# A change to a kernel

A Trainium2 kernel in raw Bass. Each change is traced through the code before it is run; then its result is given, and at the end why.

## The inputs

From the reference program:

~~~python
kernel_name = 'mk_gnn_preln_d1_gnn_r32_7f1e64'
_drawn_inputs = setup_inputs
def setup_inputs(seed: int=0):
    np.random.seed(seed)
    _w = jnp.asarray
    def _rec_inputs():
        import jax
        import jax.numpy as jnp
        _gk = jax.random.key(seed)
        x = -0.0003929 + 0.9999 * jax.random.normal(jax.random.fold_in(_gk, 1), (512, 1024), jnp.float32)
        _s = jax.random.randint(jax.random.fold_in(_gk, 2), (4096,), 0, 512, jnp.int32)
        _d = jax.random.randint(jax.random.fold_in(_gk, 3), (4096,), 0, 512, jnp.int32)
        _loop = jnp.arange(512, dtype=jnp.int32)
        src = jnp.concatenate([_s, _d, _loop])
        dst = jnp.concatenate([_d, _s, _loop])
        _o = jnp.argsort(dst, stable=True)
        src = src[_o]
        dst = dst[_o]
        return (x, src, dst)
    x, src, dst = _rec_inputs()
    def _L0_gnn_setup():
        import jax, jax.numpy as jnp
        import numpy as np
        NH, NO = (128, 384)
        N = NH + NO
        E_HH, E_OO, E_HO = (256, 1280, 512)
        E = E_HH + E_OO + E_HO
        D = 1024
        key = jax.random.key(seed)
        ks = jax.random.split(key, 12)
        w = lambda k, s: jax.random.normal(k, s, jnp.float32) * 0.02
        return {'n_f': jax.random.normal(ks[0], (N, D), jnp.float32), 'W_hh': w(ks[1], (2 * D, D)), 'b_hh': jnp.zeros((D,), jnp.float32), 'W_oo': w(ks[2], (2 * D, D)), 'b_oo': jnp.zeros((D,), jnp.float32), 'W_ho': w(ks[3], (2 * D, D)), 'b_ho': jnp.zeros((D,), jnp.float32), 'W_a': w(ks[4], (D, 1)), 'b_a': jnp.zeros((1,), jnp.float32), 'W_hn': w(ks[5], (2 * D, D)), 'b_hn': jnp.zeros((D,), jnp.float32), 'W_on': w(ks[6], (2 * D, D)), 'b_on': jnp.zeros((D,), jnp.float32), 'edge_src': jax.random.randint(ks[7], (E,), 0, N, jnp.int32), 'edge_dst': jax.random.randint(ks[8], (E,), 0, N, jnp.int32)}
    _L0_gnn_all = _L0_gnn_setup()
    _L0_gnn_in = {k: v for k, v in _L0_gnn_all.items() if k in ('W_hh', 'b_hh', 'W_oo', 'b_oo', 'W_ho', 'b_ho', 'W_a', 'b_a', 'W_hn', 'b_hn', 'W_on', 'b_on')}
    del _L0_gnn_all
    return {'x': x, 'src': src, 'dst': dst, 'L0_gnn_W_hh': _L0_gnn_in['W_hh'], 'L0_gnn_b_hh': _L0_gnn_in['b_hh'], 'L0_gnn_W_oo': _L0_gnn_in['W_oo'], 'L0_gnn_b_oo': _L0_gnn_in['b_oo'], 'L0_gnn_W_ho': _L0_gnn_in['W_ho'], 'L0_gnn_b_ho': _L0_gnn_in['b_ho'], 'L0_gnn_W_a': _L0_gnn_in['W_a'], 'L0_gnn_b_a': _L0_gnn_in['b_a'], 'L0_gnn_W_hn': _L0_gnn_in['W_hn'], 'L0_gnn_b_hn': _L0_gnn_in['b_hn'], 'L0_gnn_W_on': _L0_gnn_in['W_on'], 'L0_gnn_b_on': _L0_gnn_in['b_on']}
def setup_inputs(seed=0):
    import zlib
    import numpy as np
    out = dict(_drawn_inputs(seed))
    spreads = {'L0_gnn_b_hh': (0.0, 2.0),
     'L0_gnn_b_oo': (0.0, 2.0),
     'L0_gnn_b_ho': (0.0, 0.8),
     'L0_gnn_b_hn': (0.0, 0.1),
     'L0_gnn_b_on': (0.0, 0.1)}
    factors = {'L0_gnn_W_hh': 8.0, 'L0_gnn_W_oo': 8.0, 'L0_gnn_W_ho': 6.667, 'L0_gnn_W_a': 6.285}
    for name, (base, spread) in spreads.items():
        noise = np.random.default_rng([zlib.crc32(name.encode()), seed]).standard_normal(out[name].shape)
        drawn = base * np.exp(spread * noise) if base else spread * noise
        out[name] = jnp.asarray(drawn.astype(out[name].dtype))
    for name, factor in factors.items():
        out[name] = (out[name] * factor).astype(out[name].dtype)
    return out
~~~

## The kernel

This version passes the check below. Parts that the changes do not touch are left out, as marked.

~~~python
import concourse.bass as bass
from concourse import mybir
from contextlib import ExitStack
P = 128
N, D = 512, 1024
NB = N // P
KT = D // P
HALF = 512
NHALF = D // HALF
E_HH, E_OO = 256, 1280
E_HO = 8704 - E_HH - E_OO
T_HH, T_OO, T_HO = E_HH // P, E_OO // P, E_HO // P
# ... lines 13 to 39 stand in the diff
    n -= T_HO
    return T_HO + OO_RUNS[n % SLOTS] + n // SLOTS
def build(nc, x, src, dst, w_chunks, biases, w_a, b_a, out):
    f32, f32r, bf16, f16 = mybir.dt.float32, mybir.dt.float32r, mybir.dt.bfloat16, mybir.dt.float16
    i32, i16 = mybir.dt.int32, mybir.dt.int16
    ALU = mybir.AluOpType
    ACT = mybir.ActivationFunctionType
    AX = mybir.AxisListType
    def dram(name, shape):
        return nc.dram_tensor(name, shape, f32, kind="Internal").ap()
    h_dram = dram("h_dram", (N, D))
    node_tab = {"ho": (dram("p_ho", (N, D)), dram("q_ho", (N, D))),
                "oo": (dram("p_oo", (N, D)), dram("q_oo", (N, D)))}
    pair_tab = {k: dram(f"pairs_{k}", (N * N, 1)) for k in ("ho", "oo", "hh")}
    with ExitStack() as ctx:
        def sb(name, shape, dt):
            return ctx.enter_context(nc.sbuf_tensor(name, shape, dt))
        def shared(*specs):
            got = []
            for spec in specs[:-1]:
                with nc.sbuf_tensor(*spec) as t:
                    got.append(t)
            return got + [sb(*specs[-1])]
        def sem(name):
            return ctx.enter_context(nc.semaphore(name))
        h_t = sb("h_t", [P, 2, KT, N], f32r)
        g_raw, raw = shared(("g_raw", [P, RAW, KC, HALF], f32r), ("raw", [P, RAW, KC, HALF], f32))
# ... lines 67 to 86 stand in the diff
        att_hi, att_lo = att_t[:, 1], att_t[:, 0]
        wa = sb("wa", [P, D], f32)
        ba = sb("ba", [P, 1], f32)
        ident = sb("ident", [P, P], f32)
        warm = sb("warm", [P, 1], f32)
        node_row = sb("node_row", [P, N], f16)
        i_src = sb("i_src", [P, T_ALL], i32)
        i_dst = sb("i_dst", [P, T_ALL], i32)
        f_src = sb("f_src", [P, T_ALL], f32)
        step_at = sb("step_at", [P, T_ALL], f32)
        f_dst = sb("f_dst", [P, T_ALL], f32)
        dst_block = sb("dst_block", [P, 2, T_ALL], i32)
        dst_at = sb("dst_at", [P, 2, T_ALL], f32)
# ... lines 100 to 104 left out
        logit_half = sb("logit_half", [P, NHALF, T_HH], f32)
        logit_hh = sb("logit_hh", [P, T_HH], f32)
# ... lines 107 to 111 left out
        edge_p, edge_q = gath[:, 0], gath[:, 1]
        x_sb = gath[:, 0]
        tab_sb = [stage[:, 0], gath[:, 0, 0:2, :].rearrange("p a (b n) -> p (a b) n", n=N), stage[:, 1]]
        att = gath[:, 1, 2:4, :].rearrange("p a (b n) -> p (a b) n", n=N)
        bank = [ctx.enter_context(nc.psum_tensor(f"bank{i}", [P, HALF], f32)) for i in range(8)]
        s_x = [sem(f"x_landed{b}") for b in range(NB)]
        s_idx, s_const, s_bias, s_tabs = sem("indices_landed"), sem("constants_landed"), sem("bias_landed"), sem("pair_tables_cleared")
        s_warm = sem("warm_ready")
# ... lines 120 to 126 stand in the diff
        s_pst, s_qst = sem("p_stored"), sem("q_stored")
        s_steps, s_diff = sem("src_steps_ready"), sem("counts_ready")
        s_one, s_oused, s_cev = sem("onehot_ready"), sem("onehot_used"), sem("counts_evacuated")
        s_prow = [sem(f"p_rows_landed{i}") for i in range(SLOTS)]
        s_qrow = [sem(f"q_rows_landed{i}") for i in range(SLOTS)]
        s_esum, s_logit, s_scat = sem("edge_summed"), sem("logit_ready"), sem("logits_scattered")
        s_node = sem("node_row_ready")
        s_hhlog, s_hhscat = sem("hh_logits_ready"), sem("hh_scattered")
        s_hhev, s_hhhalf = sem("hh_evacuated"), sem("hh_half_logits")
        s_weighed, s_esums = sem("early_exps_weighed"), sem("early_exps_summed")
        s_part = sem("partial_ready")
        s_xre, s_ghi, s_glo = sem("x_reloaded"), sem("g_hi_ready"), sem("g_lo_ready")
        s_tab = [sem(f"table_loaded_{kind}") for kind in pair_tab]
        s_peak, s_exp, s_att, s_attr = sem("peak_ready"), sem("exp_ready"), sem("att_ready"), sem("att_transposed")
        s_athi, s_atlo = sem("att_hi"), sem("att_lo")
        s_fin, s_out, s_stored = sem("product_ready"), sem("out_ready"), sem("out_stored")
        s_dve = sem("vector_step")
# ... lines 144 to 147 left out
        def _(sp):
            for b in range(NB):
                sp.dma_start(x_sb[:, b], x[b * P:(b + 1) * P, :]).then_inc(s_x[b], 16)
            for c in range(2):
                sp.dma_start(raw[:, c], w_chunks[c]).then_inc(s_raw[c], 16)
# ... lines 153 to 156 left out
            for c in range(2, RAW):
                sp.dma_start(raw[:, c], w_chunks[c]).then_inc(s_raw[c], 16)
            sp.dma_start(wa[:, :], w_a.to_broadcast((P, D))).then_inc(s_const, 16)
            sp.dma_start(ba[:, :], b_a.to_broadcast((P, 1))).then_inc(s_const, 16)
            for n in range(2):
                sp.dma_start(bias[:, n], biases[n:n + 1, :].to_broadcast((P, D))).then_inc(s_bias, 16)
            sp.wait_ge(s_h, NB)
            sp.dma_start(blocks(h_dram), h_sb[:, :, :]).then_inc(s_hd, 16)
# ... lines 165 to 168 left out
            for c in range(RAW, CHUNKS):
                sp.wait_ge(s_wused, c - RAW + 1)
                sp.dma_start(raw[:, c % RAW], w_chunks[c]).then_inc(s_raw[c % RAW], 16)
            for n in range(NB * NHALF):
                b, half = ORDER[n // NHALF], n % NHALF
                sp.wait_ge(s_out, n + 1)
                sp.dma_start(out[b * P:(b + 1) * P, half * HALF:(half + 1) * HALF],
                             partial[:, b, half * HALF:(half + 1) * HALF]).then_inc(s_stored, 16)
            sp.wait_ge(s_stored, 16 * NB * NHALF)
        @block.scalar
        def _(act):
# ... lines 180 to 183 left out
                nc.scalar.activation(rstd[:, 1, b:b + 1], rstd[:, 0, b:b + 1], ACT.Sqrt).then_inc(s_std, 1)
            for b in range(NB):
                if b % 2 == 0:
                    std(b)
                    std(b + 1)
                act.wait_ge(s_norm, b // 2 + 1)
                nc.scalar.activation(h_sb[:, b], x_sb[:, b], ACT.Relu, bias=rstd[:, 3, b:b + 1],
                                     scale=rstd[:, 2, b:b + 1]).then_inc(s_h, 1)
# ... lines 192 to 201 stand in the diff
                    nc.scalar.activation(h_t[:, 0, k], bank[k][:, :], ACT.Copy).then_inc(s_thi, 1)
            split_hi(0, (0,))
            transposed_hi(0)
            split_hi(0, (1,))
            transposed_hi(KT // 2)
            act.sem_inc(s_qev, 1)
            def store_half(tab, half, side):
                act.dma_start(blocks(tab)[:, :, half * HALF:(half + 1) * HALF], stage[:, side]
                              ).then_inc((s_pst, s_qst)[side], 16)
            def store_p(n, kind):
                act.wait_ge(s_pev, n + 2)
                store_half(node_tab[kind][0], n % 2, 0)
            def evacuate_q(n, kind):
                act.wait_ge(s_wused, 4 * (n + 1))
                if n:
                    act.wait_ge(s_qst, 16 * n)
# ... lines 218 to 221 left out
                i.then_inc(s_qev, 1)
                act.wait_ge(s_qev, n + 2)
                store_half(node_tab[kind][1], n % 2, 1)
            for c in range(1, 4):
                split_hi(c)
            store_p(0, "ho")
            split_hi(4)
            evacuate_q(0, "ho")
            split_hi(5)
            split_hi(6)
            split_hi(7)
            store_p(1, "ho")
# ... lines 234 to 286 stand in the diff
            for c in range(28, 36):
                split_hi(c)
            def g_hi(q):
                act.wait_ge(s_wused, PH_G + 2 * q + 2)
                if q == 1:
                    act.wait_ge(s_part, 2)
                for b in range(NB):
                    i = nc.scalar.activation(g_split[q][0][:, b], bank[4 * (q % 2) + b][:, :], ACT.Copy)
                i.then_inc(s_ghi, 1)
            def exps(kind, ready, bias_at, order=range(NB)):
                act.wait_ge(s_peak, ready)
                for b in order:
                    nc.scalar.activation(tab_sb[kind][:, b], tab_sb[kind][:, b], ACT.Exp,
                                         bias=peak[:, bias_at, b:b + 1]).then_inc(s_exp, 1)
# ... lines 301 to 313 left out
            act.wait_ge(s_wused, CHUNKS)
            for half in range(NHALF):
                act.dma_start(x_again[:, half], blocks(x)[:, :, half * HALF:(half + 1) * HALF]).then_inc(s_xre, 16)
            for n, b in enumerate(ORDER):
                act.wait_ge(s_attr, n + 1)
                nc.scalar.activation(att_hi[:, b], bank[b][:, :], ACT.Copy).then_inc(s_athi, 1)
        @block.vector
        def _(dve):
            steps = [0]
            def step(i):
                steps[0] += 1
                i.then_inc(s_dve, 1)
                dve.wait_ge(s_dve, steps[0])
            def variance(b):
# ... lines 328 to 332 left out
                nc.vector.tensor_scalar(rstd[:, 0, b:b + 1], mv[:, b, 1:2], EPS, None, ALU.add).then_inc(s_var, 1)
            for b in range(0, NB, 2):
# ... lines 335 to 337 left out
                dve.wait_ge(s_std, b + 2)
                var, half, r = (rstd[:, n, pair] for n in range(3))
                step(nc.vector.reciprocal(r, half))
                step(nc.vector.tensor_tensor(half, r, r, ALU.mult))
                step(nc.vector.tensor_tensor(half, half, var, ALU.mult))
                step(nc.vector.tensor_scalar(half, half, -0.5, 1.5, ALU.mult, ALU.add))
                step(nc.vector.tensor_tensor(r, r, half, ALU.mult))
                nc.vector.scalar_tensor_tensor(out=rstd[:, 3, pair], in0=mv[:, pair, 0], scalar=-1.0, in1=r,
# ... lines 346 to 355 stand in the diff
                    dve.wait_ge(s_thi, k + 1)
                    nc.vector.tensor_tensor(h_t[:, 1, k], bank[k][:, :], h_t[:, 0, k].bitcast(f32), ALU.subtract
                                            ).then_inc(s_tlo, 1)
            split_lo(0, (0,))
            transposed_lo(0)
            dve.sem_inc(s_pev, 1)
            split_lo(0, (1,))
            transposed_lo(KT // 2)
            split_lo(1)
# ... lines 365 to 382 left out
            nc.vector.scalar_tensor_tensor(out=pair_hh[:, :], in0=f_dst[:, T_NODE:T_ALL], scalar=float(N),
                                           in1=f_src[:, T_NODE:T_ALL], op0=ALU.mult, op1=ALU.add).then_inc(s_index, 1)
            def evacuate_p(n, half, slot):
                dve.wait_ge(s_wused, 4 * n + 2)
# ... lines 387 to 390 left out
            def edges(n):
                slot, at = n % SLOTS, column(n)
                dve.wait_ge(s_prow[slot], 16 * (n // SLOTS) + 16)
                dve.wait_ge(s_qrow[slot], 16 * (n // SLOTS) + 16)
                p, q = edge_p[:, slot], edge_q[:, slot]
                for cols in (slice(0, HALF), slice(HALF, D)):
                    i = nc.vector.tensor_tensor(p[:, cols], p[:, cols], q[:, cols], ALU.add)
                i.then_inc(s_esum, 1)
                dve.wait_ge(s_esum, n + 1)
                nc.vector.scalar_tensor_tensor(out=p, in0=p, scalar=0.0, in1=wa[:, :], op0=ALU.max, op1=ALU.mult,
                                               accum_out=logit[:, at:at + 1]).then_inc(s_logit, 1)
            split_lo(2)
            split_lo(3)
            dve.wait_ge(s_bias, 32)
            dve.wait_ge(s_tabs, 48)
            evacuate_p(0, 0, 0)
            for c in range(4, 7):
                split_lo(c)
            dve.wait_ge(s_const, 32)
            split_lo(7)
# ... lines 411 to 522 stand in the diff
                    dve.wait_ge(s_wused, PH_TOP + 4 * half + 4)
                    for b in range(NB):
                        i = nc.vector.tensor_tensor(partial[:, b, half * HALF:(half + 1) * HALF], bank[4 * half + b][:, :],
                                                    bias[:, min(b, 1), half * HALF:(half + 1) * HALF], ALU.add)
                    i.then_inc(s_part, 1)
            def g_lo(q):
                dve.wait_ge(s_ghi, q + 1)
                if q in (1, 2):
                    dve.wait_ge(s_wused, CHUNKS - 5 + 2 * q)
                for b in range(NB):
                    i = nc.vector.tensor_tensor(g_split[q][1][:, b], bank[4 * (q % 2) + b][:, :],
# ... lines 534 to 536 left out
            def early_peak(kind, to):
                dve.wait_ge(s_tab[kind], 16)
                return nc.vector.tensor_reduce(to, tab_sb[kind], AX.X, ALU.max)
            for j in range(7):
# ... lines 541 to 547 left out
                if j == PEAK_HO:
# ... lines 549 to 551 left out
                    nc.vector.tensor_scalar(bias1, m, -1.0, ba[:, 0:1], ALU.mult, ALU.add).then_inc(s_peak, 1)
# ... lines 553 to 564 left out
            nc.vector.tensor_scalar(bias2, pk_hh, -1.0, ba[:, 0:1], ALU.mult, ALU.add).then_inc(s_peak, 1)
# ... lines 566 to 571 left out
            for n, b in enumerate(ORDER):
# ... lines 573 to 575 left out
                nc.vector.scalar_tensor_tensor(out=att[:, b], in0=tab_sb[0][:, b], scalar=drop_exp[:, b:b + 1],
                                               in1=tab_sb[1][:, b], op0=ALU.mult, op1=ALU.add,
                                               accum_out=den[:, 0, b:b + 1]).then_inc(s_att, 1)
# ... lines 579 to 583 left out
            step(nc.vector.reciprocal(den[:, 1], den[:, 0]))
            dve.wait_ge(s_xre, 32)
            for n in range(NB * NHALF):
                b, half = ORDER[n // NHALF], n % NHALF
                cols = slice(half * HALF, (half + 1) * HALF)
                dve.wait_ge(s_fin, n + 1)
                step(nc.vector.scalar_tensor_tensor(out=partial[:, b, cols], in0=bank[(4 + n) % 8][:, :],
                                                    scalar=den[:, 1, b:b + 1], in1=partial[:, b, cols],
                                                    op0=ALU.mult, op1=ALU.add))
                nc.vector.scalar_tensor_tensor(out=partial[:, b, cols], in0=partial[:, b, cols], scalar=0.0,
                                               in1=x_again[:, half, b], op0=ALU.max, op1=ALU.add).then_inc(s_out, 1)
# ... lines 595 to 603 stand in the diff
                for k in range(KT):
                    i = nc.tensor.transpose(bank[k][:, b * P:(b + 1) * P], h_sb[:, b, k * P:(k + 1) * P], ident[:, :])
                    if b == NB - 1:
# ... lines 607 to 613 stand in the diff
                        pe.wait_ge(s_pev, 1 + body + i)
# ... lines 615 to 621 stand in the diff
                        if j < 2 and base == PH_HO:
                            pe.wait_ge(s_tlo, max(kk + 1, KT // 2))
                        for b in range(NB):
                            m = products(bank[4 * (j // 2) + b][:, :], h_t[:, 0, kk, b * P:(b + 1) * P],
                                         h_t[:, 1, kk, b * P:(b + 1) * P], base + 4 * i + j, k, kk == 0, kk == KT - 1)
# ... lines 627 to 642 stand in the diff
                        side, kk = divmod(2 * k + j, KT)
                        for e in range(T_HH):
                            i = nc.tensor.transpose(bank[k][:, (2 * j + e) * P:(2 * j + e + 1) * P],
                                                    hh_rows[:, 2 * side + e, kk * P:(kk + 1) * P], ident[:, :])
                    i.then_inc(s_tr, 1)
            pe.wait_ge(s_pev, 3)
            pe.wait_ge(s_hh_rows, 64)
# ... lines 650 to 678 stand in the diff
                        for b in (range(0, 1) if j % 2 == 0 else range(1, NB)):
                            m = products(bank[4 * half + b][:, :], h_t[:, 0, kk, b * P:(b + 1) * P],
                                         h_t[:, 1, kk, b * P:(b + 1) * P], PH_TOP + 4 * half + j, k, kk == 0, kk == KT - 1)
                    m.then_inc(s_wused, 1)
            for q in range(4):
                if q < 2:
                    pe.wait_ge(s_part, q + 1)
                else:
                    pe.wait_ge(s_glo, q - 1)
                for j in range(2):
                    for k in range(KC):
                        weights(PH_G + 2 * q + j, k)
                        kk = KC * j + k
# ... lines 692 to 694 left out
                    m.then_inc(s_wused, 1)
# ... lines 696 to 702 left out
            for n in range(NB * NHALF):
                b, half = ORDER[n // NHALF], n % NHALF
                g_parts = g_split[half if b else 2 + half]
                pe.wait_ge(s_atlo, n // NHALF + 1 if n < 4 else NB)
                for a in range(NB):
                    hi, lo = att_hi[:, b, a * P:(a + 1) * P], att_lo[:, b, a * P:(a + 1) * P]
                    to = bank[(4 + n) % 8][:, :]
# ... lines 710 to 714 left out
        def _(pool):
            nc.gpsimd.memset(warm[:, :], 1.0).then_inc(s_warm, 1)
            nc.gpsimd.memset(stage[:, 0], EMPTY).then_inc(s_empty, 1)
# ... lines 718 to 721 left out
            nc.gpsimd.affine_select(out=ident[:, :], in_=ident[:, :], compare_op=ALU.not_equal, fill=1.0, base=0,
                                    pattern=[[-1, P]], channel_multiplier=1).then_inc(s_iota, 1)
            pool.wait_ge(s_index, 1)
            pool.wait_ge(s_hd, 16)
            pool.wait_ge(s_tr, KT)
# ... lines 727 to 732 left out
            def load_table(kind):
                name = ("ho", "oo", "hh")[kind]
                pool.dma_start(tab_sb[kind], pair_tab[name].rearrange("(b p n) o -> p b (n o)", p=P, n=N)
                               ).then_inc(s_tab[kind], 16)
            def p_rows(n):
                kind, slot, at = "ho" if n < T_HO else "oo", n % SLOTS, column(n)
# ... lines 739 to 741 left out
            def q_rows(n):
                kind, slot, at = "ho" if n < T_HO else "oo", n % SLOTS, column(n)
                nc.gpsimd.indirect_dma_start(edge_q[:, slot], None, node_tab[kind][1][:, :],
                                             bass.IndirectOffsetOnAxis(ap=q_index[:, at:at + 1], axis=0),
                                             bounds_check=N - 1, oob_is_err=False).then_inc(s_qrow[slot], 16)
            def scatter(n):
                kind, at = "ho" if n < T_HO else "oo", column(n)
                nc.gpsimd.indirect_dma_start(pair_tab[kind][:, :], bass.IndirectOffsetOnAxis(ap=cell[:, at:at + 1], axis=0),
                                             logit[:, at:at + 1], None).then_inc(s_scat, 16)
            pool.wait_ge(s_tabs, 48)
            pool.wait_ge(s_norm, 2)
            pool.wait_ge(s_pst, 32)
            for n in range(SLOTS):
                p_rows(n)
            pool.wait_ge(s_qst, 32)
            for n in range(SLOTS):
                q_rows(n)
            for n in range(SLOTS, T_NODE + SLOTS):
                if n == T_HO:
                    pool.wait_ge(s_pst, 64)
                    pool.wait_ge(s_qst, 64)
                if n == HH_AT:
                    pool.wait_ge(s_hhlog, 1)
                    for e in range(T_HH):
                        if e:
                            pool.wait_ge(s_hhscat, 16 * e)
                        nc.gpsimd.indirect_dma_start(pair_tab["hh"][:, :],
# ... lines 769 to 782 stand in the diff
                    load_table(0)
            pool.wait_ge(s_scat, 16 * T_NODE)
            load_table(1)
            pool.wait_ge(s_weighed, 1)
            for b in ORDER:
                nc.gpsimd.tensor_tensor(tab_sb[0][:, b], tab_sb[0][:, b], tab_sb[2][:, b], ALU.add).then_inc(s_esums, 1)
def kernel(x, src, dst, L0_gnn_W_hh, L0_gnn_b_hh, L0_gnn_W_oo, L0_gnn_b_oo, L0_gnn_W_ho, L0_gnn_b_ho,
# ... lines 790 to 796 left out
    order = [chunks(w, 0, 4, half) for w in (L0_gnn_W_ho, L0_gnn_W_oo, L0_gnn_W_hh) for half in range(NHALF)]
# ... lines 798 to 812 left out
~~~

## The check

Each version is built for the chip and then run in the instruction-level simulator with its race detector on. The run must end, and the outputs must be finite and agree with the reference within bounds. A version can fail by a data race, a semaphore race, a deadlock, NaN or inf, wrong values, a read of memory that it has not written, or a refusal by the build. The simulator fills memory that was never written with NaN and refuses most reads of bytes that still belong to an earlier tile. The race detector takes semaphore waits and drains, with what follows from them, as order. Queue order serves between TensorE's matmuls and transposes, except in the row-tile case below; on another engine it does not order a compute instruction's write after an earlier compute instruction's read, whatever the distance. It also counts as data races, when nothing orders them, two engines on one PSUM bank and 32-partition quadrant, reads included; two matmuls from different row tiles of one tiling mode into one bank and quadrant; and two Pool instructions in which different Q7 cores both read or both write the same 16 partitions, the cores being counted from each operand's start partition. A wait on an engine's compute instruction covers its earlier compute instructions. Most reads of SBUF or PSUM bytes last written under another tensor's name are refused, padding included.

## Change 1, to the kernel above

~~~diff
--- before.py
+++ after.py
@@ -13,27 +13,36 @@
 T_ALL = T_HO + T_OO + T_HH
 T_NODE = T_HO + T_OO
 KC = 4
-GROUPS = (0, T_HO // 4, T_HO // 2, T_NODE // 2, T_ALL // 2)
 PH_HO, PH_OO, PH_HH, PH_TOP, PH_G = 0, 8, 16, 24, 32
+PARTS = (tuple(range(T_HO // 2)), tuple(range(T_HO, T_NODE)), tuple(range(T_HO // 2, T_HO)), tuple(range(T_NODE, T_ALL)))
+PART_BANKS = (2, 6, 2, 6)
+PART_ENDS = (14, 19, 33, 34)
+COUNTED = sum(PARTS, ())
+HOTS = 8
+STEPS = 3
 CHUNKS = 40
 RAW = 4
 SPLIT = 3
-TILES_COUNT = 7
 TILES_OO = [2, 2, 3, 2, 2, 3, 2, 3]
-TILES_HH = [1, 1, 1, 1, 2, 1, 1, 1]
-TILES_TOP = [1, 1, 1, 1, 2, 1, 1, 1]
-TILES_G = [3, 3, 2, 3, 3, 2, 3]
+TILES_HH = [2, 2, 3, 2, 2, 3, 2, 3]
+TILES_TOP = [1, 1, 1, 2, 1, 1, 1, 2]
+TILES_G = [3, 2, 3, 2, 3, 2, 3]
+HOTS_HH = [4, 4, 4, 5, 4, 5, 0, 0]
 PEAK_HH, PEAK_HO = 5, 6
 ORDER = (1, 2, 3, 0)
 SLOTS = 5
 HO_RUNS = (0, 12, 23, 34, 45)
 OO_RUNS = (0, 2, 4, 6, 8)
-HH_AT = 52
+HH_AT = 46
 UNCHANGED = 1024.0
 PACK = 4096
 EMPTY = -3.0e38
 TINY = 1.0e-30
 EPS = 1e-5
+def order(c):
+    return c if c < PH_HH else c - (PH_TOP - PH_HH)
+def chunk_at(i):
+    return i if i < PH_HH else i + (PH_TOP - PH_HH)
 def column(n):
     if n < T_HO:
         return HO_RUNS[n % SLOTS] + n // SLOTS
@@ -67,20 +76,18 @@
         x_again, w_hi = shared(("x_again", [P, NHALF, NB, HALF], f32), ("w_hi", [P, SPLIT, KC, HALF], f32r))
         w_lo = g_raw
         gath = sb("gath", [P, 2, SLOTS, D], f32)
-        feat_hi, partial = shared(("feat_hi", [P, 2 * KT, E_HH], f32r), ("partial", [P, NB, D], f32))
-        feat_lo, g_on_left, hh_rows, h_sb = shared(("feat_lo", [P, 2 * KT, E_HH], f32r),
-                                                   ("g_on_left", [P, 2, NB, HALF], f32r),
-                                                   ("hh_rows", [P, 2 * T_HH, D], f32), ("h_sb", [P, NB, D], f32))
-        count_buf, att_t, stage = shared(("count_buf", [P, 2, NB, 2, N], bf16), ("att_t", [P, 2, NB, N], f32r),
-                                         ("stage", [P, 2, NB, HALF], f32))
-        rows = count_buf[:, 0].rearrange("p b s n -> p (b s n)")
-        row_src = rows[:, 0:4 * N].rearrange("p (g j n) -> p g j n", g=2, j=2)
-        row_dst = rows[:, 4 * N:6 * N].rearrange("p (g j m) -> p g j m", g=2, j=2)
-        step_sums = count_buf[:, 1].rearrange("p b s n -> p (b s n)").bitcast(i32).rearrange(
-            "p (k b n) -> p k b n", k=2, b=2)
+        feat, partial = shared(("feat", [P, 2 * KT, E_HH], f32), ("partial", [P, NB, D], f32))
+        count_rows, g_on_left, hh_rows, h_sb = shared(("count_rows", [P, NB, 4, N], bf16),
+                                                      ("g_on_left", [P, 2, NB, HALF], f32r),
+                                                      ("hh_rows", [P, 2 * T_HH, D], f32), ("h_sb", [P, NB, D], f32))
+        sums_buf, att_t, stage = shared(("sums_buf", [P, 2, 2, 2, N], i32), ("att_t", [P, 2, NB, N], f32r),
+                                        ("stage", [P, 2, NB, HALF], f32))
+        rows = count_rows.rearrange("p b s n -> p (b s n)")
+        row_src = rows[:, 0:2 * STEPS * N].rearrange("p (g j n) -> p g j n", g=STEPS, j=2)
+        row_dst = rows[:, 8 * N:8 * N + 4 * HOTS * P].rearrange("p (g j m) -> p g j m", g=HOTS, j=2)
+        step_sums = sums_buf[:, 1]
         counts = sb("counts", [P, 3, NB, N], i16)
-        steps_a, steps_b = (counts[:, n].rearrange("p b n -> p (b n)").bitcast(i32).rearrange("p (b n) -> p b n", b=2)
-                            for n in (1, 2))
+        pair_steps = counts[:, 2].rearrange("p b n -> p (b n)").bitcast(i32).rearrange("p (b n) -> p b n", b=2)
         g_on_right, bias = shared(("g_on_right", [P, NB, HALF], f32r), ("bias", [P, 2, D], f32))
         g_split = [(g_on_left[:, 0], g_on_left[:, 1]), (g_on_right[:, :], g_raw[:, 0]), (g_raw[:, 1], g_raw[:, 2]),
                    (h_t[:, 0, 0:NB], h_t[:, 0, NB:2 * NB])]
@@ -120,7 +127,7 @@
         s_empty, s_iota, s_index = sem("empty_ready"), sem("iota_ready"), sem("index_ready")
         s_var, s_std, s_norm, s_h = sem("variance_ready"), sem("std_ready"), sem("norm_ready"), sem("h_ready")
         s_hd, s_hh_rows = sem("h_stored"), sem("hh_rows_landed")
-        s_tr, s_thi, s_tlo = sem("transposed"), sem("transposed_hi"), sem("transposed_lo")
+        s_tr, s_thi, s_tlo, s_feat = sem("transposed"), sem("transposed_hi"), sem("transposed_lo"), sem("features_ready")
         s_raw = [sem(f"raw_landed{i}") for i in range(RAW)]
         s_whi, s_wlo, s_wused = sem("weights_hi"), sem("weights_lo"), sem("weights_used")
         s_pev, s_qev = sem("p_evacuated"), sem("q_evacuated")
@@ -192,10 +199,10 @@
             def split_hi(c, parts=(0, 1)):
                 act.wait_ge(s_raw[c % RAW], 16 * (c // RAW + 1))
                 if c >= SPLIT:
-                    act.wait_ge(s_wused, c - SPLIT + 1)
+                    act.wait_ge(s_wused, chunk_at(order(c) - SPLIT) + 1)
                 for n in parts:
                     k = slice(n * KC // 2, (n + 1) * KC // 2)
-                    nc.scalar.activation(w_hi[:, c % SPLIT, k], raw[:, c % RAW, k], ACT.Copy).then_inc(s_whi, 1)
+                    nc.scalar.activation(w_hi[:, order(c) % SPLIT, k], raw[:, c % RAW, k], ACT.Copy).then_inc(s_whi, 1)
             def transposed_hi(first):
                 for k in range(first, first + KT // 2):
                     act.wait_ge(s_tr, k + 1)
@@ -234,53 +241,53 @@
             act.dma_start(bias[:, 0], biases[2:3, :].to_broadcast((P, D))).then_inc(s_bias, 16)
             split_hi(8)
             def src_steps(g):
-                if g >= 2:
-                    act.wait_ge(s_oused, g - 1)
+                if g >= STEPS:
+                    act.wait_ge(s_oused, g - STEPS + 1)
                 for j in range(2):
-                    t = 2 * g + j
-                    i = nc.scalar.activation(row_src[:, g % 2, j], node_row[:, :], ACT.Sign, bias=step_at[:, t:t + 1])
+                    t = COUNTED[2 * g + j]
+                    i = nc.scalar.activation(row_src[:, g % STEPS, j], node_row[:, :], ACT.Sign, bias=step_at[:, t:t + 1])
                 i.then_inc(s_steps, 1)
             def evacuate_sums(n):
-                act.wait_ge(s_oused, GROUPS[n + 1])
+                act.wait_ge(s_oused, PART_ENDS[n])
                 if n >= 2:
-                    act.wait_ge(s_diff, 1)
+                    act.wait_ge(s_diff, n - 1)
                 for b in range(2):
-                    i = nc.scalar.activation(step_sums[:, n % 2, b], bank[2 * n + b][:, :], ACT.Copy)
+                    i = nc.scalar.activation(step_sums[:, n % 2, b], bank[PART_BANKS[n] + b][:, :], ACT.Copy)
                 i.then_inc(s_cev, 1)
-            def feature_hi(first):
+            def features(first):
                 for k in range(first, first + KT // 2):
                     act.wait_ge(s_tr, KT + k + 1)
-                    nc.scalar.activation(feat_hi[:, 2 * k:2 * k + 2].rearrange("p k e -> p (k e)"), bank[k][:, :],
-                                         ACT.Copy).then_inc(s_thi, 1)
+                    nc.scalar.activation(feat[:, 2 * k:2 * k + 2].rearrange("p k e -> p (k e)"), bank[k][:, :],
+                                         ACT.Copy).then_inc(s_feat, 1)
             act.wait_ge(s_index, 1)
             act.wait_ge(s_iota, 1)
-            act.wait_ge(s_pst, 32)
-            src_steps(0)
-            src_steps(1)
+            features(0)
             evacuate_q(1, "ho")
-            feature_hi(0)
-            feature_hi(KT // 2)
+            features(KT // 2)
             split_hi(9)
             split_hi(10)
-            for g in range(2, GROUPS[1]):
+            for g in range(STEPS):
                 src_steps(g)
-            act.wait_ge(s_qst, 32)
-            evacuate_sums(0)
-            for g in range(GROUPS[1], GROUPS[4]):
-                src_steps(g)
-                if g == GROUPS[2] + 1:
-                    evacuate_sums(1)
-            evacuate_sums(2)
-            evacuate_sums(3)
             for n in (2, 3):
                 split_hi(4 * n + 3)
                 store_p(n, "oo")
-                split_hi(4 * n + 4)
-                split_hi(4 * n + 5)
+                if n == 2:
+                    split_hi(4 * n + 4)
+                    split_hi(4 * n + 5)
                 evacuate_q(n, "oo")
-                split_hi(4 * n + 6)
-            for c in range(19, 28):
+                if n == 2:
+                    split_hi(4 * n + 6)
+            act.wait_ge(s_qst, 64)
+            for g in range(STEPS, T_ALL // 2):
+                src_steps(g)
+                for n in range(3):
+                    if g == PART_ENDS[n] + 1:
+                        evacuate_sums(n)
+            evacuate_sums(2)
+            for c in range(24, 27):
                 split_hi(c)
+            evacuate_sums(3)
+            split_hi(27)
             act.wait_ge(s_hhlog, 1)
             for n in range(2):
                 act.dma_start(bias[:, n], biases[3 + n:4 + n, :].to_broadcast((P, D))).then_inc(s_bias, 16)
@@ -346,10 +353,10 @@
                                                op0=ALU.mult, op1=ALU.mult).then_inc(s_norm, 1)
             def split_lo(c, parts=(0, 1)):
                 for n in parts:
-                    dve.wait_ge(s_whi, 2 * c + (n + 1))
+                    dve.wait_ge(s_whi, 2 * order(c) + (n + 1))
                     for k in range(n * KC // 2, (n + 1) * KC // 2):
                         i = nc.vector.tensor_tensor(w_lo[:, c % RAW, k], raw[:, c % RAW, k],
-                                                    w_hi[:, c % SPLIT, k].bitcast(f32), ALU.subtract)
+                                                    w_hi[:, order(c) % SPLIT, k].bitcast(f32), ALU.subtract)
                     i.then_inc(s_wlo, 1)
             def transposed_lo(first):
                 for k in range(first, first + KT // 2):
@@ -411,112 +418,93 @@
             dve.wait_ge(s_pst, 16)
             evacuate_p(1, 1, 0)
             split_lo(8)
-            dve.wait_ge(s_iota, 1)
-            dve.wait_ge(s_pst, 32)
-            def feature_lo(first):
-                for k in range(first, first + KT // 2):
-                    dve.wait_ge(s_thi, KT + k + 1)
-                    hi, lo = (t[:, 2 * k:2 * k + 2].rearrange("p k e -> p (k e)") for t in (feat_hi, feat_lo))
-                    dve.wait_ge(s_tr, 2 * KT)
-                    nc.vector.tensor_tensor(lo, bank[k][:, :], hi.bitcast(f32), ALU.subtract).then_inc(s_tlo, 1)
             def one_hot(g):
-                if g >= 2:
-                    dve.wait_ge(s_oused, g - 1)
+                if g >= HOTS:
+                    dve.wait_ge(s_oused, g - HOTS + 1)
                 for j in range(2):
-                    t = 2 * g + j
-                    i = nc.vector.tensor_scalar(row_dst[:, g % 2, j], node_row[:, 0:2 * P], dst_at[:, 0, t:t + 1],
+                    t = COUNTED[2 * g + j]
+                    i = nc.vector.tensor_scalar(row_dst[:, g % HOTS, j], node_row[:, 0:2 * P], dst_at[:, 0, t:t + 1],
                                                 dst_at[:, 1, t:t + 1], ALU.is_equal, ALU.mult)
                 i.then_inc(s_one, 1)
-            one_hot(0)
-            one_hot(1)
-            def difference(to, n):
+            def halves(of):
+                return of.rearrange("p b n -> p (b n)").bitcast(i16).rearrange("p (b n h) -> p b n h", b=2, h=2)[:, :, :, 0]
+            def unpack(n, kind, pairs, spare, again):
                 dve.wait_ge(s_cev, n + 1)
                 sums = step_sums[:, n % 2]
-                nc.vector.tensor_tensor(to[:, :, 1:N], sums[:, :, 1:N], sums[:, :, 0:N - 1], ALU.subtract)
+                nc.vector.tensor_tensor(pairs[:, :, 1:N], sums[:, :, 1:N], sums[:, :, 0:N - 1], ALU.subtract)
                 for b in range(2):
-                    i = nc.vector.tensor_tensor(to[:, b, 0:1], sums[:, b, 0:1], sums[:, b, N - 1:N], ALU.add)
+                    i = nc.vector.tensor_tensor(pairs[:, b, 0:1], sums[:, b, 0:1], sums[:, b, N - 1:N], ALU.add)
                 step(i)
-            def upper(to, of):
-                return nc.vector.tensor_scalar(to, of, 13, None, ALU.logical_shift_right)
-            def lower(to, of):
-                of = of.rearrange("p b n -> p (b n)").bitcast(i16).rearrange("p (b n h) -> p b n h", b=2, h=2)[:, :, :, 0]
-                return nc.vector.tensor_scalar(of if to is None else to, of, 2 * PACK - 1, None, ALU.bitwise_and)
-            def halves(of):
-                return of.rearrange("p b n -> p (b n)").bitcast(i16).rearrange("p (b n h) -> p b n h", b=2, h=2)[:, :, :, 0]
-            def double(to, of):
-                return nc.vector.tensor_scalar(to, of, 2.0, None, ALU.mult)
-            def counts_ho():
-                difference(steps_a, 0)
-                difference(steps_b, 1)
-                upper(step_sums[:, 0], steps_a)
-                step(upper(step_sums[:, 1], steps_b))
-                nc.vector.tensor_tensor(step_sums[:, 0], step_sums[:, 0], step_sums[:, 1], ALU.add)
-                lower(None, steps_a)
-                step(lower(None, steps_b))
-                nc.vector.tensor_tensor(counts[:, 0, 0:NB:2], halves(steps_a), halves(steps_b), ALU.add)
-                step(double(counts[:, 0, 1:NB:2], step_sums[:, 0]))
-            def counts_oo():
-                difference(steps_b, 2)
-                lower(counts[:, 1, 0:NB:2], steps_b)
-                step(upper(step_sums[:, 0], steps_b))
-                step(double(counts[:, 1, 1:NB:2], step_sums[:, 0]))
-            def counts_hh():
-                difference(step_sums[:, 0], 3)
-                lower(counts[:, 2, 0:NB:2], step_sums[:, 0])
-                step(upper(step_sums[:, 1], step_sums[:, 0]))
-                double(counts[:, 2, 1:NB:2], step_sums[:, 1]).then_inc(s_diff, 1)
-            feature_lo(0)
-            feature_lo(KT // 2)
-            one_hot(2)
-            one_hot(3)
-            split_lo(9)
-            for n in range(TILES_COUNT):
-                for g in range(4 + 5 * n, min(9 + 5 * n, GROUPS[4])):
+                step(nc.vector.tensor_scalar(spare, pairs, 13, None, ALU.logical_shift_right))
+                low, high = counts[:, kind, 0:NB:2], counts[:, kind, 1:NB:2]
+                if again:
+                    step(nc.vector.tensor_scalar(halves(pairs), halves(pairs), 2 * PACK - 1, None, ALU.bitwise_and))
+                    nc.vector.tensor_tensor(low, low, halves(pairs), ALU.add)
+                    i = nc.vector.scalar_tensor_tensor(out=high, in0=spare, scalar=2.0, in1=high, op0=ALU.mult, op1=ALU.add)
+                else:
+                    nc.vector.tensor_scalar(low, halves(pairs), 2 * PACK - 1, None, ALU.bitwise_and)
+                    i = nc.vector.tensor_scalar(high, spare, 2.0, None, ALU.mult)
+                step(i)
+                dve.sem_inc(s_diff, 1)
+            hots = [0]
+            def one_hots(n):
+                for g in range(hots[0], min(hots[0] + n, T_ALL // 2)):
                     one_hot(g)
-                edges(n)
-            counts_ho()
-            dve.sem_inc(s_diff, 1)
-            counts_oo()
-            counts_hh()
-            done = [TILES_COUNT]
+                hots[0] += n
+            done = [0]
             def tiles(n):
                 for t in range(done[0], done[0] + n):
                     edges(t)
                 done[0] += n
+            dve.wait_ge(s_iota, 1)
+            dve.wait_ge(s_tr, 2 * KT)
+            one_hots(HOTS)
+            split_lo(9)
             for j in range(8):
                 tiles(TILES_OO[j])
-                split_lo(10 + j)
+                if j < 6:
+                    split_lo(10 + j)
                 if j in (1, 5):
                     half = j // 4
                     dve.wait_ge(s_pst, 32 + 16 * half)
-                    dve.wait_ge(s_oused, GROUPS[4])
                     evacuate_p(2 + half, half, 1)
-            for half in range(NHALF):
-                for j in range(4):
-                    c = 18 + 4 * half + j
-                    tiles(TILES_HH[4 * half + j])
-                    split_lo(c)
-                    if j == 3:
-                        dve.wait_ge(s_bias, 48)
-                        dve.wait_ge(s_pst, 64)
-                        dve.wait_ge(s_qst, 64)
-                        dve.wait_ge(s_wused, PH_HH + 4 * half + 4)
-                        for e in range(T_HH):
-                            i = nc.vector.tensor_tensor(stage[:, 0, e], bank[4 * half + e][:, :],
-                                                        bias[:, 0, half * HALF:(half + 1) * HALF], ALU.add)
-                        i.then_inc(s_hhev, 1)
-                        dve.wait_ge(s_hhev, half + 1)
-                        for e in range(T_HH):
-                            i = nc.vector.scalar_tensor_tensor(out=stage[:, 1, e], in0=stage[:, 0, e], scalar=0.0,
-                                                               in1=wa[:, half * HALF:(half + 1) * HALF],
-                                                               op0=ALU.max, op1=ALU.mult,
-                                                               accum_out=logit_half[:, half, e:e + 1])
-                        i.then_inc(s_hhhalf, 1)
-                        dve.wait_ge(s_hhhalf, half + 1)
-            nc.vector.tensor_tensor(logit_hh[:, :], logit_half[:, 0], logit_half[:, 1], ALU.add).then_inc(s_hhlog, 1)
+            hh_edges = bias[:, 1].rearrange("p (e n) -> p e n", n=HALF)
+            def weigh_hh(half):
+                dve.wait_ge(s_bias, 48)
+                dve.wait_ge(s_wused, PH_HH + 4 * half + 4)
+                for e in range(T_HH):
+                    i = nc.vector.tensor_tensor(hh_edges[:, e], bank[4 * half + e][:, :],
+                                                bias[:, 0, half * HALF:(half + 1) * HALF], ALU.add)
+                i.then_inc(s_hhev, 1)
+                dve.wait_ge(s_hhev, half + 1)
+                for e in range(T_HH):
+                    i = nc.vector.scalar_tensor_tensor(out=hh_edges[:, e], in0=hh_edges[:, e], scalar=0.0,
+                                                       in1=wa[:, half * HALF:(half + 1) * HALF],
+                                                       op0=ALU.max, op1=ALU.mult,
+                                                       accum_out=logit_half[:, half, e:e + 1])
+                i.then_inc(s_hhhalf, 1)
+                dve.wait_ge(s_hhhalf, half + 1)
             for j in range(8):
+                tiles(TILES_HH[j])
+                one_hots(HOTS_HH[j])
+                if j == 4:
+                    weigh_hh(0)
+                    unpack(0, 0, pair_steps, step_sums[:, 0], False)
+                if j == 5:
+                    unpack(1, 1, pair_steps, step_sums[:, 1], False)
+                if j >= 6:
+                    split_lo(18 + j)
+            for j in range(8):
+                if j == 0:
+                    weigh_hh(1)
+                    nc.vector.tensor_tensor(logit_hh[:, :], logit_half[:, 0], logit_half[:, 1], ALU.add
+                                            ).then_inc(s_hhlog, 1)
                 tiles(TILES_TOP[j])
                 split_lo(26 + j)
+                if j == 1:
+                    unpack(2, 0, pair_steps, step_sums[:, 0], True)
+                if j == 2:
+                    unpack(3, 2, step_sums[:, 0], step_sums[:, 1], False)
                 if j in (3, 7):
                     half = j // 4
                     dve.wait_ge(s_bias, 80)
@@ -595,9 +583,10 @@
         @block.tensor
         def _(pe):
             def products(to, hi, lo, c, k, first, last):
-                nc.tensor.matmul(to, hi, w_hi[:, c % SPLIT, k], start=first, stop=False)
-                nc.tensor.matmul(to, hi, w_lo[:, c % RAW, k], start=False, stop=False)
-                return nc.tensor.matmul(to, lo, w_hi[:, c % SPLIT, k], start=False, stop=last)
+                w_high, w_low = w_hi[:, order(c) % SPLIT, k], w_lo[:, c % RAW, k]
+                nc.tensor.matmul(to, hi, w_high, start=first, stop=False)
+                nc.tensor.matmul(to, hi, w_low, start=False, stop=False)
+                return nc.tensor.matmul(to, lo, w_high, start=False, stop=last)
             pe.wait_ge(s_iota, 1)
             for b in range(NB):
                 pe.wait_ge(s_h, b + 1)
@@ -607,7 +596,7 @@
                         i.then_inc(s_tr, 1)
             def weights(chunk, k):
                 if k % (KC // 2) == 0:
-                    pe.wait_ge(s_wlo, 2 * chunk + (k // (KC // 2) + 1))
+                    pe.wait_ge(s_wlo, 2 * order(chunk) + (k // (KC // 2) + 1))
             def node_products(base, body, i):
                 for j in range(4):
                     if j == 0:
@@ -615,7 +604,7 @@
                     if j == 2:
                         pe.wait_ge(s_qev, 1 + body + i)
                         if base == PH_OO:
-                            pe.wait_ge(s_cev, 4)
+                            pe.wait_ge(s_feat, KT)
                     for k in range(KC):
                         kk = KC * (j % 2) + k
                         weights(base + 4 * i + j, k)
@@ -627,16 +616,22 @@
                     m.then_inc(s_wused, 1)
             for half in range(NHALF):
                 node_products(PH_HO, 0, half)
-            def count_groups(n):
-                for g in range(GROUPS[n], GROUPS[n + 1]):
-                    pe.wait_ge(s_one, g + 1)
-                    pe.wait_ge(s_steps, g + 1)
-                    for j in range(2):
-                        for b in range(2):
-                            i = nc.tensor.matmul(bank[2 * n + b][:, :], row_dst[:, g % 2, j, b * P:(b + 1) * P],
-                                                 row_src[:, g % 2, j], start=g + j == GROUPS[n],
-                                                 stop=g + j == GROUPS[n + 1])
-                    i.then_inc(s_oused, 1)
+            counted = [0]
+            def count_group():
+                g = counted[0]
+                counted[0] += 1
+                part = next(n for n in range(4) if g < PART_ENDS[n])
+                first = PART_ENDS[part - 1] if part else 0
+                if g == first and part >= 2:
+                    pe.wait_ge(s_cev, part - 1)
+                pe.wait_ge(s_one, g + 1)
+                pe.wait_ge(s_steps, g + 1)
+                for j in range(2):
+                    for b in range(2):
+                        i = nc.tensor.matmul(bank[PART_BANKS[part] + b][:, :], row_dst[:, g % HOTS, j, b * P:(b + 1) * P],
+                                             row_src[:, g % STEPS, j], start=(g, j) == (first, 0),
+                                             stop=(g, j) == (PART_ENDS[part] - 1, 1))
+                i.then_inc(s_oused, 1)
             def transpose_rows(first):
                 for k in range(first, first + KT // 2):
                     for j in range(2):
@@ -650,29 +645,34 @@
             transpose_rows(0)
             pe.wait_ge(s_qev, 3)
             transpose_rows(KT // 2)
-            pe.wait_ge(s_tlo, KT + KT // 2)
-            count_groups(0)
-            count_groups(1)
-            pe.wait_ge(s_tlo, 2 * KT)
-            count_groups(2)
-            count_groups(3)
-            pe.wait_ge(s_cev, 2)
+            pe.wait_ge(s_feat, KT // 2)
             for half in range(NHALF):
                 node_products(PH_OO, 2, half)
             pe.wait_ge(s_pev, 5)
-            pe.wait_ge(s_qev, 5)
             for half in range(NHALF):
                 for j in range(4):
+                    c = PH_HH + 4 * half + j
+                    pe.wait_ge(s_raw[c % RAW], 16 * (c // RAW + 1))
                     for k in range(KC):
-                        weights(PH_HH + 4 * half + j, k)
                         kk = KC * j + k
                         for e in range(T_HH):
-                            m = products(bank[4 * half + e][:, :], feat_hi[:, kk, e * P:(e + 1) * P],
-                                         feat_lo[:, kk, e * P:(e + 1) * P], PH_HH + 4 * half + j, k, kk == 0, kk == 2 * KT - 1)
-                    m.then_inc(s_wused, 1)
+                            m = nc.tensor.matmul(bank[4 * half + e][:, :], feat[:, kk, e * P:(e + 1) * P],
+                                                 raw[:, c % RAW, k], start=kk == 0, stop=kk == 2 * KT - 1)
+                        if k == KC - 1:
+                            m.then_inc(s_wused, 1)
+                        if half == 0 and kk == 0:
+                            pe.wait_ge(s_qev, 5)
+                        else:
+                            count_group()
+                        if half and kk in (3, 7, 11):
+                            count_group()
             for half in range(NHALF):
                 pe.wait_ge(s_hhev, half + 1)
+                if half:
+                    pe.wait_ge(s_cev, 4)
                 for j in range(4):
+                    if half == 0 and j == 1:
+                        pe.wait_ge(s_cev, 3)
                     for k in range(KC):
                         weights(PH_TOP + 4 * half + j, k)
                         kk = KC * (j // 2) + k
@@ -769,14 +769,15 @@
                                                      bass.IndirectOffsetOnAxis(ap=pair_hh[:, e:e + 1], axis=0),
                                                      logit_hh[:, e:e + 1], None).then_inc(s_hhscat, 16)
                 pool.wait_ge(s_logit, n - SLOTS + 1)
+                if n > SLOTS:
+                    pool.wait_ge(s_scat, 16 * (n - SLOTS))
+                scatter(n - SLOTS)
                 if n < T_NODE:
                     p_rows(n)
                     q_rows(n)
-                if n > SLOTS:
-                    pool.wait_ge(s_scat, 16 * (n - SLOTS))
-                scatter(n - SLOTS)
                 if n == HH_AT + 1:
                     pool.wait_ge(s_hhscat, 16 * T_HH)
+                    pool.wait_ge(s_diff, 4)
                     load_table(2)
                 if n == T_HO + SLOTS:
                     pool.wait_ge(s_scat, 16 * T_HO)
~~~

### Trace

1. The diff, hunk by hunk.
- Constants: `PARTS`, `PART_BANKS`, `PART_ENDS`, `HOTS`, `STEPS`, new tile lists, `HH_AT` 52 to 46, `order`/`chunk_at`.
- Buffers: `feat`, `count_rows`, `sums_buf`, `pair_steps`, and semaphore `s_feat`.
- ACT: `split_hi` slots, `src_steps` over three slots, `evacuate_sums`, `features`, chunks 16 to 23 no longer split.
- DVE: `split_lo` counts, eight one-hot slots, `unpack`, `weigh_hh` in `bias[:, 1]`, new interleaving.
- PE: HH as fp32 matmuls straight from `raw`, with count groups between them; new waits before TOP.
- Pool: scatter before the gathers, `s_diff` 4 before `load_table(2)`.

2. Counts. T_HO=56, T_OO=10, T_HH=2. `PARTS` has 28, 10, 28 and 2 tiles, so 14, 5, 14 and 1 groups: ends 14, 19, 33, 34. One-hots: 8 + (4+4+4+5+4+5) = 34. PE calls `count_group` 15 times in half 0 (kk 0 waits on `s_qev` instead) and 16+3 times in half 1: 34. ACT makes 3 + 31 step pairs. All agree.

3. Tiles: 19+19+10+18 = 66 = T_NODE. The old lists give 7+19+9+9+19 = 63, so three tiles were issued in unprinted code. Whether that code takes the remainder or a fixed three is left out; no finding rests on it.

4. Bytes. `count_rows` is 4·4·512·2 = 16384, as are `h_sb`, `hh_rows` and `g_on_left`. `row_src` takes elements 0 to 3071 and `row_dst` 4096 to 8191: disjoint. `feat` 16·256·4 = 16384 equals `partial`. `sums_buf` 8·512·4 = 16384; `[:, 1]` is exactly the bytes of `stage[:, 1]`. No growth.

5. Chunk numbering. `split_hi(24)`: order 16, slot 1, waits `s_wused` 14, and slot 1 last held chunk 13. `split_hi(26)` waits 16. `split_hi(27)`: order 19, slot 1, `chunk_at(16)`=24, waits 25: chunk 24 is the last user. DVE waits `2 * order(c) + (n + 1)`, 33 for chunk 24; ACT has then produced 32 increments for chunks 0 to 15 plus one. PE waits on `s_wlo` with the same formula. Splits run 0 to 15 then 24 onward on both engines. Closed.

6. HH reads `raw[:, c % RAW, k]`. Chunk 16: `s_raw[0]` must be 80, the sum of chunks 0, 4, 8, 12, 16. The slot held `w_lo` under `g_raw`, but the DMA rewrites it whole as `raw` after `s_wused` 13. Chunk 20 overwrites it only after `s_wused` 17, on the last matmul of chunk 16. `feat` and `raw` are both f32, 128 by 128 against 512 columns into one bank: legal.

7. Are `row_src`/`row_dst` written while PE still transposes `hh_rows`? DVE has `dve.wait_ge(s_tr, 2 * KT)`. ACT passes `features(KT // 2)`, whose last wait is `s_tr` 16. Both cover the transposes, which waited for the gathers. Slot reuse: `one_hot(8)` waits `s_oused` 1, `src_steps(3)` waits 1; at g=20 the waits are 13 and 18. Each names the previous user of the slot. The removed `s_pst` 32 wait protected `stage[:, 0]`, where these rows no longer live.

8. PSUM. Features read banks 0 to 3 and then 4 to 7; OO P products wait `s_feat` 4, Q products wait 8. HH half 0 writes banks 0, 1 after `s_pev` 5. Counts use 2, 3, then 6, 7 after `s_qev` 5. HH half 1 uses 4, 5. Group 19 returns to 2, 3 with `s_cev` 1; group 33 to 6, 7 with `s_cev` 2. TOP j=0 writes only bank 0 after `s_hhev` 1; j=1 writes banks 1 to 3 after `s_cev` 3; half 1 waits `s_hhev` 2 and `s_cev` 4. Interleaved accumulation groups never share a bank, so by the Trainium skill's PSUM page no group's start clears the bits of another.

9. `step_sums`. ACT writes it after `s_qst` 64, the four Q stores. Evacuation 0 comes at g=15 (`s_oused` 14), 1 at g=20 (19), 2 after the loop (33, `s_diff` 1), 3 after chunk 26 (34, `s_diff` 2). `unpack(0)` overwrites its own sums with `spare`, after the `step` that ends their reading. `unpack(3)` reads half 1 and uses half 0 for pairs, free after `unpack(2)`. `pair_steps` lies in `counts[:, 2]`, last used by `unpack(2)`, before `unpack(3)` fills it. `load_table(2)` into the same bytes waits `s_diff` 4.

10. Values. A pair difference is 2·c0 + 8192·c1. The mask 8191 gives 2·c0, shift 13 then doubling gives 2·c1. For part 2 the shift precedes the in-place mask, then both are added to `counts[:, 0]`. Kinds 0, 1, 0, 2 match HO, OO, HO, HH. Shapes are [P, 2, 512] throughout.

11. `hh_edges` overwrites `bias[:, 1]`. Is DVE's own earlier read in `evacuate_p(3)` ordered? Queue order would not do, but `edges` waits on `s_esum` in between, which covers earlier DVE instructions. Half 1 rewrites after `s_hhhalf` 1. The ACT bias reload waits `s_hhlog`, itself after `s_hhhalf` 2.

12. Cycles. Group 33 needs one-hots up to DVE j=5 and `s_cev` 2; those precede `unpack(1)`. Evacuation 2 needs `s_diff` 1 from j=4, before `split_lo(24)` at j=6. Evacuation 3 needs `s_diff` 2, from j=5. `split_hi(27)` needs chunk 24, whose low part comes at j=6. `unpack(3)` precedes tile 41, so pool at n=47 (logit 43) finds `s_diff` 4 reachable. At n=46 pool waits `s_hhlog`, issued with 38 tiles done, all gathered earlier. At G j=6 table 0 needs 57 logits and at least 63 tiles precede it. No cycle appears.

13. Pool order. `p_rows(n)` still follows `s_logit` n-4, so slot n%5 is free; the earlier scatter only adds waiting. `count_rows.rearrange` on the tensor itself is a form the language permits. The kernel-local `order` list does not shadow the global inside `build`.

14. Weighing. No printed line yields a fault. The riskiest access is the count evacuation sharing `stage[:, 1]`, closed by `s_qst` 64, the `s_diff` waits and `pool.wait_ge(s_diff, 4)`. What remains is the unprinted tile remainder. The forecast is a pass.

Verdict before the run: it passes the check (chance of passing: 81 in 100).

### Result

The version passed the check. It also gave the right result on a Trainium2 chip.

## Why change 1 passed

A near version failed with a data race:

~~~text
RaceCondition: Single-core race (core 0)
WRITE(count_rows) without proper synchronization with prior op WRITE(count_rows) which is DVE instruction #104, but this WRITE is only synchronized with DVE instructions through #99.
[cut]
~~~

From that version to this one:

~~~diff
--- before.py
+++ after.py
@@ -85,5 +85,5 @@
         rows = count_rows.rearrange("p b s n -> p (b s n)")
         row_src = rows[:, 0:2 * STEPS * N].rearrange("p (g j n) -> p g j n", g=STEPS, j=2)
-        row_dst = rows[:, 8 * N - 2 * HOTS * P:8 * N + 2 * HOTS * P].rearrange("p (g j m) -> p g j m", g=HOTS, j=2)
+        row_dst = rows[:, 8 * N:8 * N + 4 * HOTS * P].rearrange("p (g j m) -> p g j m", g=HOTS, j=2)
         step_sums = sums_buf[:, 1]
         counts = sb("counts", [P, 3, NB, N], i16)
~~~

The layout of `count_rows` is the tightest place. Three step slots of 1024 bf16 elements put `row_src` in elements 0 to 3071. `rows[:, 8 * N:8 * N + 4 * HOTS * P]` puts the eight one-hot slots of 512 elements in 4096 to 8191. The ranges are disjoint and end exactly at the buffer's 8192 elements.

The near version starts `row_dst` at `8 * N - 2 * HOTS * P`, element 2048. Its slots 0 and 1 then lie on step slot 2, elements 2048 to 3071. DVE fills them in `one_hots(HOTS)`, and ACT fills step slot 2 in `src_steps(2)`. With g below `STEPS` that call has no `s_oused` wait, and no printed wait orders it with those one-hot writes. The message fits: a write to `count_rows` meets DVE write #104 while ordered only through #99. The likely pair is `src_steps(2)` against an instruction of `one_hot(0)` or `one_hot(1)`; the message does not name the calls.

The deciding rule, from the message and the stated check, is that two engines' writes to the same bytes need an order. Here no shared byte is left, so none is needed. Slot reuse within each range is held by the waits `g - HOTS + 1` and `g - STEPS + 1` on `s_oused`.

The trace in hindsight. The forecast was right. Step 4 decided it: it computed both element ranges and found them disjoint, the very property the near version lacks. Step 7 added the reuse waits, and its values for g=20, 13 and 18, recount correctly. Step 14 named the shared `stage[:, 1]` bytes as riskiest; the near run shows the `count_rows` split to be the sharper edge, and step 4 had closed it. Step 3 left the tile remainder to unprinted lines, and step 11 rests on the unprinted body of `evacuate_p`. The pass settles step 3's doubt for this version: the printed lists sum to 66, and the outputs agreed.

To carry over. When a change carves one buffer into two rings of slots filled by different engines, compute each ring's first and last element from its slot count, since the first trips round a ring may have no wait to cover an overlap.
